# A change to a kernel

A Trainium2 kernel in raw Bass. Each change is traced through the code before it is run; then its result is given, and at the end why.

## The inputs

From the reference program:

~~~python
kernel_name = 'mk_decoder_preln_d4_seqx_r8_fec6e7'
~~~

The reference program's inputs, by name, type and shape:

~~~text
x: float32 [8, 256, 128]
ctx_1024: float32 [8, 512, 128]
mask_SxS2_bf1: bool [256, 512]
mask_BxS2_ik0: int32 [8, 512]
L0_attn_w_qkv: float32 [128, 3072]
L0_attn_w_out: float32 [1024, 128]
L0_attn_b_out: float32 [128]
L0_xattn_Wq: float32 [128, 128]
L0_xattn_bq: float32 [128]
L0_xattn_Wk: float32 [128, 128]
L0_xattn_bk: float32 [128]
L0_xattn_Wv: float32 [128, 128]
L0_xattn_bv: float32 [128]
L0_xattn_Wo: float32 [128, 128]
L0_xattn_bo: float32 [128]
L0_ffn_gate_w: float32 [8, 128]
L0_ffn_w13_weight: float32 [8, 512, 128]
L0_ffn_w2_weight: float32 [8, 128, 256]
L1_attn_Wq: float32 [128, 128]
L1_attn_bq: float32 [128]
L1_attn_Wk: float32 [128, 128]
L1_attn_bk: float32 [128]
L1_attn_Wv: float32 [128, 128]
L1_attn_bv: float32 [128]
L1_xattn_Wq: float32 [128, 128]
L1_xattn_bq: float32 [128]
L1_xattn_Wk: float32 [128, 128]
L1_xattn_bk: float32 [128]
L1_xattn_Wv: float32 [128, 128]
L1_xattn_bv: float32 [128]
L1_ffn_W_r: float32 [128, 128]
L1_ffn_W_k: float32 [128, 128]
L1_ffn_W_v: float32 [128, 128]
L1_ffn_mu_r: float32 [128]
L1_ffn_mu_k: float32 [128]
L2_attn_W_qkv: float32 [128, 384]
L2_attn_b_qkv: float32 [384]
L2_attn_W_proj: float32 [128, 128]
L2_attn_b_proj: float32 [128]
L2_xattn_Wq: float32 [128, 128]
L2_xattn_bq: float32 [128]
L2_xattn_Wk: float32 [128, 128]
L2_xattn_bk: float32 [128]
L2_xattn_Wv: float32 [128, 128]
L2_xattn_bv: float32 [128]
L2_xattn_Wo: float32 [128, 128]
L2_xattn_bo: float32 [128]
L2_ffn_clip_x: float32 [1]
L2_ffn_clip_down: float32 [1]
L2_ffn_w_gate: float32 [352, 128]
L2_ffn_w_up: float32 [352, 128]
L2_ffn_w_down: float32 [128, 352]
L3_attn_W_q: float32 [128, 128]
L3_attn_b_q: float32 [128]
L3_attn_W_k: float32 [128, 128]
L3_attn_b_k: float32 [128]
L3_attn_W_v: float32 [128, 128]
L3_attn_b_v: float32 [128]
L3_attn_W_o: float32 [128, 128]
L3_attn_b_o: float32 [128]
L3_xattn_Wq: float32 [128, 128]
L3_xattn_Wk: float32 [128, 128]
L3_xattn_Wv: float32 [128, 128]
L3_xattn_Wo: float32 [128, 128]
L3_xattn_Wg: float32 [128, 128]
L3_xattn_bg: float32 [128]
L3_ffn_qweights: int32 [6, 128, 128]
L3_ffn_scales: float32 [6, 128, 8]
L3_ffn_biases: float32 [6, 128]
L3_ffn_lora_a: float32 [6, 32, 128]
L3_ffn_lora_b: float32 [6, 128, 32]
L3_ffn_ln_gamma: float32 [3, 128]
L3_ffn_ln_beta: float32 [3, 128]
~~~

## The kernel

This version passes the check below. Parts that the changes do not touch are left out, as marked.

~~~python
from contextlib import ExitStack
import numpy as np
import concourse.bass as bass
from concourse import mybir
F32 = mybir.dt.float32
BF16 = mybir.dt.bfloat16
U8 = mybir.dt.uint8
I32 = mybir.dt.int32
ALU = mybir.AluOpType
ACT = mybir.ActivationFunctionType
X = mybir.AxisListType.X
ENG = mybir.EngineType
P = 128
B, S, SC, D = 8, 256, 512, 128
T = B * S
TC = B * SC
NT = 512
H, DH = 16, 8
# ... lines 19 to 34 left out
XI = XH * XDH
NE, NI = 8, 256
QI = 352
QB = (128, 128, QI - 256)
# ... lines 39 to 41 left out
    def __init__(self, ctx, nc, name):
        self.sem = ctx.enter_context(nc.semaphore(name))
        self.base = 0
    def at(self, n):
        return n + self.base
    def advance(self, n):
        self.base += n
class Signals(dict):
    def __init__(self, ctx, nc):
        self.ctx, self.nc = ctx, nc
# ... lines 52 to 54 left out
    def advance(self, **counts):
        for name, n in counts.items():
            self[name].advance(n)
class Core:
    pass
def setup(nc, ctx, io):
    c = Core()
    c.nc, c.io = nc, io
    def sb(name, shape, dt):
        return ctx.enter_context(nc.sbuf_tensor(name, shape, dt))
# ... lines 65 to 80 left out
    c.ps = ctx.enter_context(nc.psum_tensor("ps", [P, 8, NT], F32))
    c.sig = Signals(ctx, nc)
    c.q_scratch = nc.dram_tensor("q_scratch", [P, NPROD, T], BF16).ap()
    c.k_scratch = nc.dram_tensor("k_scratch", [P, NPROD, TC], BF16).ap()
    return c
ATT_W = 3 * P + P + 4 + P + P + 1
C_IDENT, C_EPS = 0, P
# ... lines 88 to 90 left out
C_MAGIC = C_SUM + 32
# ... lines 92 to 95 left out
SU = 64
# ... lines 97 to 100 left out
    def __init__(self, c, start=0):
        self.c, self.at = c, start
# ... lines 103 to 125 left out
def keep_clock(c, pe, n, bank=7, width=NT):
    for _ in range(n):
        pe.matmul(c.ps[:, bank, 0:width], c.ident_b[:, :], c.mask_b[:, 0:width], start=True, stop=True, skip_group_check=True)
def norm_variance(c, pe, square, out):
    for j in range(4):
        mm = c_matmul(pe, out[:, j:j + 1], square[:, j * P:(j + 1) * P], c.mean_w[:, 0:1])
# ... lines 132 to 134 left out
        mm = pe.transpose(out[:, j * P:(j + 1) * P], rstd[:, j:j + 1].to_broadcast([P, P]), c.ident[:, :])
# ... lines 136 to 139 left out
    def __init__(self, c, cv, mean=(0, 1, 2, 3), var=(6, 7, 6, 7), spread=(0, 1, 2, 3), padded=None, begun=False):
        self.c, self.padded = c, padded
        self.centred, self.square = cv.f32(4, NT), cv.f32(4, NT)
        self.std, self.rstd = c.small[:, 0:16], c.small[:, 16:32]
        self.mean_at, self.var_at, self.spread_at = AFTER_COMBINE if begun else mean, var, spread
        self.begun = begun
# ... lines 146 to 162 left out
    def preload(self, act):
        c = self.c
        act.activation(c.small[:, NT:NT + 1], c.consts[:, C_EPS:C_EPS + 1], ACT.Sqrt)
    def squares(self, act, t):
        g = self.c.sig
        act.wait_ge(g["ln_centred"].sem, g["ln_centred"].at(t + 1))
        act.activation(self.square[:, t, :], self.centred[:, t, :], ACT.Square).then_inc(g["ln_square"].sem, 1)
    def deviation(self, act, t):
        c, g = self.c, self.c.sig
        act.wait_ge(g["ln_var"].sem, g["ln_var"].at(t + 1))
        act.activation(self.std[:, 4 * t:4 * t + 4], c.ps[:, self.var_at[t], 0:4], ACT.Sqrt,
                       bias=c.consts[:, C_EPS:C_EPS + 1]).then_inc(g["ln_std"].sem, 1)
    def centre(self, dve, t):
        if not self.begun:
            self.begin_centre(dve, t)
# ... lines 178 to 194 left out
    def advance(self):
        self.c.sig.advance(ln_mean=4, ln_centred=4, ln_square=4, ln_var=4, ln_std=4, ln_rstd=4, ln_spread=4, ln_scaled=4)
def norm_pe(norm, pe, follow=None, arrive=None, idle_bank=None):
# ... lines 198 to 216 left out
def norm_act(norm, act, follow=None):
    norm.preload(act)
    for t in range(4):
        norm.squares(act, t)
        if t:
            norm.deviation(act, t - 1)
    if follow:
        follow(0)
    norm.deviation(act, 3)
    if follow:
        for t in range(1, 4):
            follow(t)
# ... lines 229 to 240 left out
    norm = Norm(c, Carver(c), padded=padded)
# ... lines 242 to 252 left out
class FirstLoads:
    def __init__(self, c):
        cv = Carver(c, ARENA_W - B * S - MASK_W // 4)
        self.kmask = cv.f32(B * S)[0:PAIRS, :].bitcast(I32)
        self.masks = cv.f32(MASK_W // 4).bitcast(U8)
# ... lines 258 to 260 left out
    norm = Norm(c, Carver(c))
# ... lines 262 to 272 left out
            sp.wait_ge(g["made"].sem, g["made"].at(4))
# ... lines 274 to 300 left out
                pool.memset(c.q_stack[i][:, :, :], 1.0).then_inc(g["made"].sem, 1)
                pool.memset(c.k_stack[i][:, :, :], 1.0).then_inc(g["made"].sem, 1)
            pool.wait_ge(g["cleared"].sem, g["cleared"].at(2))
            for i in range(2):
                pool.memset(c.v_pad[i][:, :, :, DH:DH + 1], 1.0).then_inc(g["made"].sem, 1)
    norm.advance()
    g.advance(x_in0=16, x_in1=16, x_in2=16, x_in3=16, consts_in=16, mean_made=1, cleared=2, made=6)
# ... lines 308 to 310 left out
    pool.tensor_scalar(c.mask_b[:, :], first.masks, -1.0, -NEG, ALU.add, ALU.mult).then_inc(g["made"].sem, 1)
    pool.tensor_scalar(c.kmask_b[:, :], first.kmask, 0.0, NEG, ALU.is_equal, ALU.mult).then_inc(g["made"].sem, 1)
def linear_attention(c):
    nc, g, ps = c.nc, c.sig, c.ps
    cv = Carver(c)
    NB = XI // P
    kexp = [cv.f32(NB, S) for _ in range(2)]
    w = cv.f32(4 * XI + 1)
    wq, wk = w[:, 0:XI], w[:, XI:2 * XI]
# ... lines 320 to 326 left out
    through = cv.f32(NB, P)
# ... lines 328 to 347 left out
    with nc.Block() as block:
# ... lines 349 to 361 left out
            pe.wait_ge(g["weights_in"].sem, g["weights_in"].at(16))
# ... lines 363 to 430 left out
                        mm.then_inc(g["through"].sem, 1)
# ... lines 432 to 442 left out
        def _(act):
            def step(it, par, front, back):
# ... lines 445 to 458 left out
                if front:
                    for u in range(4):
                        act.wait_ge(g["k_max"].sem, g["k_max"].at(s * 4 + u + 1))
                        for j in range(2):
                            blk = 2 * u + j
                            mm = act.activation(kexp[par][:, blk, :], ps[:, u % 2, j * S:(j + 1) * S], ACT.Exp,
                                                bias=kmax[par][:, blk:blk + 1], accum_out=ksum[par][:, blk:blk + 1])
# ... lines 466 to 468 left out
                        act.wait_ge(g["through"].sem, g["through"].at(b * 2 + u + 1))
# ... lines 470 to 480 left out
        def _(dve):
            def step(it, par, front, back):
# ... lines 483 to 499 left out
                def q_sum(t):
                    dve.wait_ge(g["q_exp"].sem, g["q_exp"].at(s * 2 + t + 1))
                    dve.tensor_reduce(qsum[t], heads(qtok[par][:, t, :]), X, ALU.add).then_inc(g["q_sum"].sem, 1)
# ... lines 503 to 505 left out
                    dve.reciprocal(qrec[t], qsum[t]).then_inc(g["q_recip"].sem, 1)
                if back:
# ... lines 508 to 510 left out
                    dve.reciprocal(krec, ksum[prv]).then_inc(g["k_recip"].sem, 1)
# ... lines 512 to 536 left out
    g.advance(weights_in=16, cleared=1, loaded=96, made=2)
# ... lines 538 to 543 left out
W_BV, W_BQ, W_BK, W_BO = 3 * P, 4 * P, 4 * P + 1, 4 * P + 2
# ... lines 545 to 560 left out
def load_weights(c, eng, slot, name):
    src = c.io[name]
    eng.dma_start(c.att_w[slot][:, 0:src.shape[1]], src).then_inc(c.sig[f"loaded{slot}"].sem, 16)
# ... lines 564 to 567 left out
def store_parts(c, eng, which, nk, t0, t1, sem):
    qpart, kpart = split_parts(c, nk)
    part, scratch, step = (qpart, c.q_scratch, 2 * S) if which == "q" else (kpart, c.k_scratch, 2 * nk)
    at = slice(t0 * step, t1 * step)
    for r, a, count in PRODUCTS:
        if which == "q":
            src = part[:, a, at].unsqueeze(1).to_broadcast([P, count, (t1 - t0) * step])
        else:
# ... lines 576 to 584 stand in the diff
    nc, g, ps = c.nc, c.sig, c.ps
    w = c.att_w[slot]
# ... lines 587 to 590 left out
    norm = Norm(c, Carver(c, A_REST), var=(4, 4, 4, 4), spread=(2, 3, 2, 3), begun=begun)
# ... lines 592 to 613 left out
    def sync(sp):
        load_weights(c, sp, slot, name)
# ... lines 616 to 622 left out
        sp.wait_ge(g["parts"].sem, g["parts"].at(first))
# ... lines 624 to 628 left out
    def tensor(pe):
# ... lines 630 to 636 left out
        def unit(x, u):
            n = units.index((x, u))
            if n == 0:
                pe.wait_ge(g[f"loaded{slot}"].sem, g[f"loaded{slot}"].at(16))
# ... lines 641 to 686 left out
        keep_clock(c, pe, PARTS_WAIT, bank=bank_of(kind, n))
    def scalar(act):
        def second(n):
            x, u = units[n]
            part = qpart if x == "q" else kpart
            act.wait_ge(g["rest"].sem, g["rest"].at(n + 1))
            act.activation(part[:, 1, u * NT:(u + 1) * NT], rest[:, n % 4, :], ACT.Identity).then_inc(g["part1"].sem, 1)
        def unit(x, u):
            n = units.index((x, u))
            part, bias = (qpart, W_BQ) if x == "q" else (kpart, W_BK)
            act.wait_ge(g["qk_proj"].sem, g["qk_proj"].at(n + 1))
            act.activation(part[:, 0, u * NT:(u + 1) * NT], ps[:, bank_of("rest", n), :], ACT.Identity,
                           bias=w[:, bias:bias + 1]).then_inc(g["part0"].sem, 1)
# ... lines 700 to 729 left out
    def vector(dve):
        bv = w[:, W_BV:W_BV + P].unsqueeze(1)
        def subtract(x, u):
            n = units.index((x, u))
            part, bias = (qpart, W_BQ) if x == "q" else (kpart, W_BK)
            if n >= 4:
                dve.wait_ge(g["parts"].sem, g["parts"].at(n - 3))
# ... lines 737 to 739 left out
        def values(u):
# ... lines 741 to 775 left out
    def gpsimd(pool):
        for n, (x, u) in enumerate(units):
            part, s = qpart if x == "q" else kpart, slice(u * NT, (u + 1) * NT)
            pool.wait_ge(g["part1"].sem, g["part1"].at(n + 1))
            pool.tensor_tensor(part[:, 2, s], rest[:, n % 4, :], part[:, 1, s], ALU.subtract).then_inc(g["parts"].sem, 1)
    def advance():
        norm.advance()
        n = len(units)
        g.advance(qk_proj=n, v_proj=nv, part0=n, rest=n, part1=n, parts=n, v_kept=nv, stored_first=2 * STORES)
        g[f"loaded{slot}"].advance(16)
        if from_ctx:
            g.advance(**{f"ctx_in{t}": 16 for t in TS})
        if gated:
            g.advance(gate_in=4, gate_out=4)
    return Program(sync, tensor, scalar, vector, gpsimd, advance, len(units), nv, norm)
def load_stacks(c, sp, par, hf, q_at, k_at, nk, key_mask_at=None):
    sem = c.sig[f"stacked{par}{hf}"].sem
    prs = slice(HALF * hf, HALF * hf + HALF)
    for e in range(2):
        for stack, scratch, at, m in ((c.q_stack, c.q_scratch, q_at, S), (c.k_stack, c.k_scratch, k_at, nk)):
# ... lines 796 to 800 left out
class AttendBuffers:
    def __init__(self, c, wide):
        sm = c.small
        self.summed = fold(c.arena[:, A_SUMMED:A_V], (GROUPS, T))
        self.vt = fold(c.arena[:, A_V:A_REST], (TC // P, P))
        cv = Carver(c, A_REST)
        self.probs = [cv.f32(2 * NT if wide else NT) for _ in range(8)]
        self.maxrow = [c.max_rows[:, i * S:i * S + S] for i in range(2)]
        self.junk = [sm[:, at:at + NT // 2].bitcast(BF16) for at in (352, 656)]
        self.mx = [fold(sm[:, 32 * i:32 * i + 32], (2, 2, 2, HALF)) for i in range(2)]
        self.m3 = [fold(sm[:, 64 + 48 * i:64 + 48 * i + 48], (2, 2, HALF, 3)) for i in range(2)]
        self.nm = [fold(sm[:, 160 + 32 * i:192 + 32 * i], (2, 2, 2, HALF)) for i in range(2)]
        self.parts = [fold(sm[:, 288 + 32 * i:320 + 32 * i].bitcast(BF16), (2, 2, 2, 2, HALF)) for i in range(2)]
        self.ones = sm[:, 640:640 + HALF]
        if wide:
            self.maxrow = [c.max_rows[:, i * S:i * S + S] for i in range(GROUPS)]
            self.mx, self.nm = ([fold(sm[:, at + 32 * i:at + 32 * i + 32], (GROUPS, 2, 2, 2)) for i in range(2)] for at in (0, 160))
            self.parts = [fold(sm[:, 288 + 32 * i:320 + 32 * i].bitcast(BF16), (GROUPS, 2, 2, 2, 2)) for i in range(2)]
def attend_steps(nc, engine, body, unrolled=False):
# ... lines 820 to 830 left out
def attend_transfers(c, buf, sp, nk, key_mask, made):
# ... lines 832 to 845 left out
    early = nk == S
    if early:
        place(0, 0)
    sp.wait_ge(g["parts"].sem, g["parts"].at(made.parts))
# ... lines 850 to 871 left out
def attend_split(c, buf, dve, s, hf, par):
    g = c.sig
    n = buf.nm[par][:, hf, :, :, :].rearrange("p e t r -> p t e r")
    part = buf.parts[par][:, hf, :, :, :, :]
# ... lines 876 to 907 left out
        mm = pe.transpose(turned_max(c, hf)[:, t * P:(t + 1) * P],
                          buf.parts[par][:, hf, t, :, :, :].rearrange("p e a r -> p (e a r)"), c.ident_b[:, :])
    mm.then_inc(g["turned"].sem, 1)
# ... lines 911 to 913 left out
    act.wait_ge(g["turned"].sem, g["turned"].at(s * 2 + hf + 1))
# ... lines 915 to 972 left out
    part = buf.parts[par][:, q, :, :, :, :]
# ... lines 974 to 1007 left out
        mm = pe.transpose(wide_turned(c, q)[:, t * P:(t + 1) * P],
                          buf.parts[par][:, q, t, :, :, :].rearrange("p e a r -> p (e a r)"), c.ident_b[:, :])
    mm.then_inc(g["turned"].sem, 1)
# ... lines 1011 to 1013 left out
    act.wait_ge(g["turned"].sem, g["turned"].at(s * GROUPS + q + 1))
# ... lines 1015 to 1018 left out
    nc, g, ps = c.nc, c.sig, c.ps
# ... lines 1020 to 1023 left out
    scale = DH ** -0.5
# ... lines 1025 to 1119 left out
        act.wait_ge(g["parts"].sem, g["parts"].at(made.parts))
# ... lines 1121 to 1150 left out
    def vector(dve):
        def step(s):
            par = s % 2
            for n in range(NSCORE):
                i, t = n // 2, n % 2
                q, e, r = i // 4, i % 2, i // 2 % 2
                out = buf.mx[par][:, q, e, t, r:r + 1]
                dve.wait_ge(g["scores"].sem, g["scores"].at(s * NSCORE + n + 1))
                if masked:
                    dve.tensor_tensor_reduce(buf.junk[t], ps[:, t, :], c.mask_b[:, M_X + t * SC:M_X + (t + 1) * SC], 1.0, FLOOR,
                                             op0=ALU.add, op1=ALU.max, accum_out=out).then_inc(g["maxed"].sem, 1)
                else:
                    dve.tensor_reduce(out, ps[:, t, :], X, ALU.max).then_inc(g["maxed"].sem, 1)
                if n % 8 == 7:
                    dve.wait_ge(g["maxed"].sem, g["maxed"].at(s * NSCORE + n + 1))
                    dve.tensor_scalar(buf.nm[par][:, q, :, :, :], buf.mx[par][:, q, :, :, :], FLOOR, -1.0, ALU.max, ALU.mult)\
                       .then_inc(g["row_max"].sem, 1)
        for s in range(B):
            step(s)
    def advance():
        if masked:
            g["half_masked"].advance(2 * H * B)
        attend_advance(c, NSCORE, LOADS, GROUPS)
    return Program(sync, tensor, scalar, vector, gpsimd, advance)
def attend_advance(c, nscore, loads, turns=2):
    c.sig.advance(row_max=turns * B, cleared=int(turns > 2), scores=nscore * B, stored_q=STORES, stored_k1=STORES, stored_k2=STORES, stored_k3=STORES, maxed=nscore * B, negmax=turns * B, turned=turns * B, turned_out=turns * B,
                  logits=H * B, probs=H * B, summed=GROUPS * B, summed_out0=2 * B, summed_out1=2 * B, v_padded=B, max_rounded=turns * B,
                  **{f"max_placed{q}": 32 * B for q in range(turns)},
                  **{f"stacked{i}{j}": 16 * loads * B // 2 for i in range(2) for j in range(2)})
def attend_short(c, key_mask, made, gated=False):
    nc, g, ps = c.nc, c.sig, c.ps
# ... lines 1182 to 1185 left out
    scale = DH ** -0.5
# ... lines 1187 to 1326 left out
    def advance():
        g["over_blocks"].advance(4 * B)
        g["masked"].advance(H * B)
        attend_advance(c, NSCORE, LOADS)
# ... lines 1331 to 1333 left out
def shift_attention(c, slot, name):
    nc, g, ps = c.nc, c.sig, c.ps
    w = c.att_w[slot]
    W_OUT, BIAS = 3 * P, 4 * P
# ... lines 1338 to 1346 left out
    norm = Norm(c, Carver(c, norm_at))
    sm = c.small
    top, total, part = (fold(sm[:, 64 * i:64 * i + 64], (2, SU // 2)) for i in (1, 2, 3))
    NU = S // SU
    SB, ZB = 4, 6
    scale = DH ** -0.5
# ... lines 1353 to 1365 left out
        at = PAD + SU * u - 2 * o
# ... lines 1367 to 1373 left out
    with nc.Block() as block:
# ... lines 1375 to 1492 left out
        def _(act):
            def keep(t):
                if t == 0:
                    act.wait_ge(g[f"loaded{slot}"].sem, g[f"loaded{slot}"].at(16))
                for n in range(3):
# ... lines 1498 to 1500 left out
                    act.activation(out, ps[:, 4 + m % 2, :].rearrange("p (b s) -> p b s", b=2), ACT.Identity,
                                   bias=w[:, BIAS + n:BIAS + n + 1]).then_inc(g["qkv_kept"].sem, 1)
            norm_act(norm, act, keep)
            act.activation(c.small[:, 648:649], c.consts[:, C_EPS:C_EPS + 1], ACT.Exp)
            for u in range(NU):
                act.wait_ge(g["less_max"].sem, g["less_max"].at(u + 1))
                e = soft[u % 2][:, 0:1 + 2 * npairs(u), :]
                act.activation(e, e, ACT.Exp, scale=scale).then_inc(g["probs"].sem, 1)
        @block.vector
        def _(dve):
# ... lines 1511 to 1519 left out
            def less_max(u):
# ... lines 1521 to 1523 left out
                dve.tensor_reduce(top, sc.rearrange("p h o n -> p h n o"), X, ALU.max).then_inc(g["max_raw"].sem, 1)
# ... lines 1525 to 1530 left out
            def divide(u):
# ... lines 1532 to 1535 left out
                dve.tensor_reduce(tot, e.rearrange("p o m -> p m o"), X, ALU.add).then_inc(g["summed"].sem, 1)
                dve.wait_ge(g["summed"].sem, g["summed"].at(u + 1))
                dve.reciprocal(rec, tot).then_inc(g["recip"].sem, 1)
# ... lines 1539 to 1586 left out
    norm.advance()
    g.advance(cleared=3, picks=4, qkv_kept=12, qkv_proj=12, scores=NU, pool_products=pool_products[-1],
# ... lines 1589 to 1595 stand in the diff
    cv = Carver(c, A_V)
    num, out, recip = cv.f32(NTI, NT), cv.f32(NTI, NT), cv.f32(S)
# ... lines 1598 to 1605 left out
    def tensor(pe):
# ... lines 1607 to 1623 left out
        for h in range(2):
            for t in TS:
                r = slice(32 * t, 32 * t + 32)
# ... lines 1627 to 1636 left out
        begin_mean(pe, NTI - 1)
    def scalar(act):
# ... lines 1639 to 1644 stand in the diff
            dve.wait_ge(g["out_proj"].sem, g["out_proj"].at(t + 1))
            xt = c.xT[:, t * NT:(t + 1) * NT]
# ... lines 1647 to 1649 left out
        if guard:
            dve.tensor_scalar(recip, ps[:, 0, 0:S], 1e-30, None, ALU.max).then_inc(g["den_fixed"].sem, 1)
            dve.wait_ge(g["den_fixed"].sem, g["den_fixed"].at(1))
# ... lines 1653 to 1658 stand in the diff
            dve.tensor_tensor(out[:, t, :], ps[:, SPREAD[t], :], num[:, t, :], ALU.mult).then_inc(g["quotient"].sem, 1)
            if t:
# ... lines 1661 to 1666 left out
    def gpsimd(pool):
        if gated:
# ... lines 1669 to 1671 left out
    def advance():
        g.advance(den=1, den_recip=1, num=NTI, num_kept=NTI, den_spread=NTI, quotient=NTI, out_proj=NTI, added=NTI)
        if gated:
            g.advance(num_gated=NTI)
        if guard:
            g.advance(den_fixed=1)
    return Program(None, tensor, scalar, vector, gpsimd, advance)
TURN_COLS = 5 + 2 * B
class TurnedWeights:
    def __init__(self, c):
        cv = Carver(c, ARENA_W - 2 * B * P)
        self.turned = cv.f32(2, B, P)
        cv = Carver(c, ARENA_W - 2 * B * P - 4 * B * P - 5 * P)
        self.table = cv.f32(2, B, P)
        self.other = cv.f32(2, B, P)
        self.raw = cv.f32(5, P)
        self.cols = c.small[:, 704:704 + TURN_COLS]
        self.bias = [c.small[:, 736 + B * i:736 + B * i + B] for i in range(4)]
# ... lines 1690 to 1694 left out
def turn_product(c, pool, n):
# ... lines 1696 to 1699 left out
    pool.tensor_tensor(tw.turned[:, n, :, :], raw, tw.table[:, 0, :, :], ALU.mult).then_inc(g["turn_made"].sem, 1)
    pool.tensor_tensor(tw.bias[n], col, tw.cols[:, 5:5 + B], ALU.mult).then_inc(g["turn_made"].sem, 1)
def turn_swapped(c, pool, n):
# ... lines 1703 to 1705 left out
    pool.tensor_tensor(tw.bias[2 + n], col, tw.cols[:, 5 + B:5 + 2 * B], ALU.mult).then_inc(g["turn_made"].sem, 1)
def turn_sum(c, pool, n):
    g, tw = c.sig, TurnedWeights(c)
    pool.wait_ge(g["turn_made"].sem, g["turn_made"].at(8))
    pool.tensor_tensor(tw.turned[:, n, :, :], tw.turned[:, n, :, :], tw.other[:, n, :, :], ALU.add).then_inc(g["turn_made"].sem, 1)
    pool.tensor_tensor(tw.bias[n], tw.bias[n], tw.bias[2 + n], ALU.add).then_inc(g["turn_made"].sem, 1)
def batch_attention(c):
    nc, g, ps = c.nc, c.sig, c.ps
# ... lines 1714 to 1723 left out
    norm = Norm(c, Carver(c, norm_at))
    sm = c.small
    top, total, part = (sm[:, 64 * i:64 * i + 64] for i in (1, 2, 3))
    NU = S // SU
    SB, OB = 4, 6
    scale = 1.0 / np.sqrt(DH)
    ADDED = 2
    def products(eng, u, p):
        at = slice(SU * u, SU * (u + 1))
# ... lines 1733 to 1919 left out
    g.advance(turn_in=48, turn_made=12, cleared=2, qkv_kept=20, qkv_proj=12, scores=NU,
              pool_products=NU * (NP - 1), dve_products=NU, weighted=2 * NU * NP, added=ADDED * NU, less_max=NU, normed=NU,
              spread=2 * NU, residual=NU, out_proj=NU, probs=NU, max_raw=NU, summed=2 * NU, recip=NU)
def wide_head_attention(c, slot):
    nc, g, ps = c.nc, c.sig, c.ps
# ... lines 1925 to 1997 left out
                        mm.then_inc(g["turned"].sem, 1)
# ... lines 1999 to 2030 left out
                        act.wait_ge(g["turned"].sem, g["turned"].at(b * 2 + t + 1))
# ... lines 2032 to 2069 left out
    g.advance(staged=B, q_proj=B, k_proj=B, v_proj=B, q_kept=B, k_kept=B, v_kept=B, normed=2 * B, turned=2 * B,
              turned_out=2 * B, probs=2 * B, scores=2 * B, residual=B, summed=B, max_raw=2 * B, maxed=2 * B, recip=2 * B,
              src_in0=16 * B // 2, src_in1=16 * B // 2)
    g[f"loaded{slot}"].advance(16)
NTI = T // NT
def tiles(nc, engine, body):
    body(0)
    with nc.Fori(1, NTI, 1, engines=[engine]) as t:
        body(t)
LAG = 17
# ... lines 2080 to 2092 left out
def experts(c):
# ... lines 2094 to 2100 left out
    early = Carver(c, (LAG - 1) * NT)
# ... lines 2102 to 2118 left out
    def slot(u):
# ... lines 2120 to 2126 left out
    def tensor(pe):
# ... lines 2128 to 2163 left out
        def down(u):
            t, n = u // U, u % U
            pe.wait_ge(g["act_made"].sem, g["act_made"].at(u + 1))
            if n == 0 and t >= 2:
                pe.wait_ge(g["residual"].sem, g["residual"].at(t - 1))
            pe.matmul(ps[:, 6 + t % 2, :], w2[:, n * P:(n + 1) * P], slot(u), start=(n == 0), stop=(n == U - 1),
                      skip_group_check=True).then_inc(g["down"].sem, 1)
# ... lines 2171 to 2181 left out
    def scalar(act):
        def silu(u):
            act.wait_ge(g["gate"].sem, g["gate"].at(u + 1))
            if u >= RING_UNITS:
                act.wait_ge(g["down"].sem, g["down"].at(u - RING_UNITS + 1))
            act.activation(slot(u), ps[:, 2 + u % 2, :], ACT.Silu).then_inc(g["silu"].sem, 1)
        def keep_share(p):
            act.wait_ge(g["share_in"].sem, g["share_in"].at(p + 1))
            if p >= 2:
                act.wait_ge(g["act_made"].sem, g["act_made"].at(2 * p - 2))
            act.activation(share_e[p % 2], ps[:, p % 2, :], ACT.Identity).then_inc(g["share_out"].sem, 1)
        norm_act(norm, act)
        act.activation(c.small[:, NT:NT + 1], c.consts[:, C_EPS:C_EPS + 1], ACT.Exp)
        act.wait_ge(g["maxed"].sem, g["maxed"].at(1))
        act.activation(e, lg, ACT.Exp).then_inc(g["probs"].sem, 1)
        for u in range(N + LAG):
            v = u - LAG
            if u < N:
                silu(u)
            if v >= -SPREAD_LEAD and (v + SPREAD_LEAD) % 2 == 0 and v + SPREAD_LEAD < N:
                keep_share((v + SPREAD_LEAD) // 2)
    def vector(dve):
        made, done = [0], [0]
        def link(mm):
            made[0] += 1
            mm.then_inc(g["route_chain"].sem, 1)
            dve.wait_ge(g["route_chain"].sem, g["route_chain"].at(made[0]))
        def wide(v, n=NE):
            return v.to_broadcast([P, TT, n])
        def gated():
# ... lines 2212 to 2290 left out
    def advance():
        norm.advance()
        g.advance(weights_in=16, experts_in=16, late_in=32, scores=1, shares=1, shares_kept=2, turned=1, maxed=1, probs=1, made=3, compared=2 * 3 + 2 * (NE - 1),
                  route_chain=links[0], share_in=N // 2, share_out=N // 2, gate=N, up=N, silu=N, gated=N, act_made=N, down=N, residual=NTI)
    return Program(sync, tensor, scalar, vector, gpsimd, advance, norm=norm)
def token_shift_ffn(c):
# ... lines 2297 to 2309 left out
    with nc.Block() as block:
# ... lines 2311 to 2363 left out
        def _(pe):
# ... lines 2365 to 2371 left out
            def down(t):
                pe.wait_ge(g["k_square"].sem, g["k_square"].at(t + 1))
                pe.matmul(ps[:, t, :], w[:, 2 * P:3 * P], k2[:, t, :], start=True, stop=True).then_inc(g["down"].sem, 1)
# ... lines 2375 to 2396 left out
    g.advance(weights_in=16, cleared=1, shift_step=NTI, k_relu=NTI, k_square=NTI, mixed=2 * NTI, down=NTI, r_out=NTI,
              gated=NTI, k_proj=NTI, q_proj=NTI)
NL = 6
NB = NL // 2
LORA_W = (NL + NB) * P + NL + 2 * NB
class LoraWeights:
    def __init__(self, c, cv):
        self.c = c
        self.wT = fold(c.lora[:, 0:NL * P], (NL, P))
        self.up_shift = fold(c.lora[:, NL * P:(NL + NB) * P], (NB, P))
        self.cols = c.lora[:, (NL + NB) * P:LORA_W]
        self.qw, self.wf = cv.f32(NL * P), cv.f32(NL * P)
        self.qs, self.centring = cv.f32(NL * P // LG), cv.f32(P)
        self.lab, self.turned_up, self.up_b = cv.f32(2, NL * P), cv.f32(NB, LR), cv.f32(NB, P)
# ... lines 2411 to 2424 left out
    def centre(self, dve):
        c, g = self.c, self.c.sig
        dve.tensor_tensor(self.centring, c.ident[:, :], c.mean_w[:, :], ALU.subtract).then_inc(g["centring"].sem, 1)
# ... lines 2428 to 2435 left out
    def keep_shift(self, act, bank):
        c, g = self.c, self.c.sig
        act.wait_ge(g["lora_centred"].sem, g["lora_centred"].at(1))
        act.activation(self.up_shift.rearrange("p a n -> p (a n)"), c.ps[:, bank, 0:NB * P], ACT.Identity).then_inc(g["lora_kept"].sem, 1)
        act.activation(self.up_b[0:LR, :, :].rearrange("p a n -> p (a n)"), c.ps[0:LR, bank + 1, 0:NB * P], ACT.Identity)\
           .then_inc(g["lora_kept"].sem, 1)
    def turn(self, pe, n, bank):
# ... lines 2443 to 2446 left out
        for i in (2 * n, 2 * n + 1):
            out = c.ps[:, bank, i % 2 * P:(i % 2 + 1) * P]
            w, up = slice(i * P, (i + 1) * P), i % 2 == 0
# ... lines 2450 to 2452 left out
    def keep(self, act, n, bank):
        c, g = self.c, self.c.sig
        act.wait_ge(g["lora_turned"].sem, g["lora_turned"].at(n + 1))
        act.activation(self.wT[:, 2 * n:2 * n + 2, :].rearrange("p a n -> p (a n)"), c.ps[:, bank, 0:2 * P], ACT.Identity)
    def advance(self):
        self.c.sig.advance(late_in=32, lora_in=48, dequant=2, centring=1, lora_centred=1, lora_kept=2, lora_turned=3)
def quantised_ffn(c):
# ... lines 2460 to 2462 left out
    QN = len(QB)
    U, N = QN, QN * NTI
    h = cv.f32(QN, T)
    cv.at = A_REST + S
    w, wr = cv.f32(3, QN * P), cv.f32(3, QN * P)
    wq, wT = cv.bf16(3, QN * P), cv.bf16(3, QN * P)
    xr = cv.f32(T)
    xq = cv.bf16(T)
    hq = cv.bf16(QN, T)
    clip = cv.f32(2)
    sm = c.small
    wmax, wscale, wrec = sm[:, 40:47], sm[:, 48:55], sm[:, 56:63]
    sig, amax = sm[:, 64:66], sm[:, 68:71]
    top, scale, rec = sm[:, 72:74], sm[:, 74:76], sm[:, 76:78]
    up_scale, down_scale = sm[:, 80:86], sm[:, 86:87]
    hmax = sm[:, 88:88 + NTI + 1]
    lora = LoraWeights(c, cv)
    magic = c.consts[:, C_MAGIC:C_MAGIC + 1]
    made = [0]
    def unit(v, u):
# ... lines 2483 to 2497 stand in the diff
            pe.wait_ge(g["x_max"].sem, g["x_max"].at(n))
            for k in range(n):
                mm = pe.transpose(ps[:, 7, k * P:(k + 1) * P], amax[:, col + k:col + k + 1].to_broadcast([P, P]), c.ident[:, :])
            mm.then_inc(g["max_turned"].sem, 1)
        def gate_up(u):
# ... lines 2503 to 2508 left out
            pe.matmul(ps[:, n, :], wT[:, 0, n * P:(n + 1) * P], x, start=True, stop=True).then_inc(g["gate"].sem, 1)
            if t:
                pe.wait_ge(g["gated"].sem, g["gated"].at(u - U + 1))
            pe.matmul(ps[:, U + n, :], wT[:, 1, n * P:(n + 1) * P], x, start=True, stop=True).then_inc(g["up"].sem, 1)
        def down(t):
            for n in range(U):
                if n:
                    pe.wait_ge(g["quantised"].sem, g["quantised"].at(NTI + (U - 1) * t + n))
                else:
                    pe.wait_ge(g["h_topped"].sem, g["h_topped"].at(t + 1))
# ... lines 2519 to 2574 stand in the diff
            silu(u)
        lora.keep_shift(act, 6)
        act.wait_ge(g["scaled"].sem, g["scaled"].at(2))
        for u in range(N):
            act.activation(unit(h, u), unit(h, u), ACT.Identity, scale=rec[:, 1:2], bias=magic).then_inc(g["rounded"].sem, 1)
# ... lines 2580 to 2602 stand in the diff
               .then_inc(g["lifted"].sem, 1)
        def top_x(t):
            dve.wait_ge(g["lifted"].sem, g["lifted"].at(t + 1))
            dve.tensor_scalar(norm.tile(xq, t), norm.tile(xq, t), 127.0, None, ALU.min).then_inc(g["quantised"].sem, 1)
        def gated(u):
# ... lines 2608 to 2610 left out
            dve.scalar_tensor_tensor(unit(h, u), ps[:, n, :], up_scale[:, n:n + 1], unit(h, u), ALU.mult, ALU.mult)\
               .then_inc(g["gated"].sem, 1)
        def tile_max(col, t, n0, n1):
            dve.wait_ge(g["gated"].sem, g["gated"].at(U * t + n1))
            dve.tensor_reduce(hmax[:, col:col + 1], h[:, n0:n1, t * NT:(t + 1) * NT], mybir.AxisListType.XY, ALU.max, apply_absolute_value=True)\
# ... lines 2616 to 2622 left out
        def residual(t):
            dve.wait_ge(g["down"].sem, g["down"].at(t + 1))
# ... lines 2625 to 2641 stand in the diff
                norm.invert(dve, t + 2)
            norm.scale(dve, t)
            if t == 0:
                dve.wait_ge(g["ln_scaled"].sem, g["ln_scaled"].at(1))
# ... lines 2646 to 2657 stand in the diff
        top_x(1)
        for u in range(N):
# ... lines 2660 to 2662 left out
            gated(u)
            if u % U == 0 and u:
                tile_max(u // U - 1, u // U - 1, 0, U)
            if u == N - 1:
                tile_max(NTI - 1, NTI - 1, 0, U - 1)
# ... lines 2668 to 2674 stand in the diff
                lift(t * U + n)
                if n > 1:
# ... lines 2677 to 2682 left out
    def gpsimd(pool):
        for i in range(3):
            pool.wait_ge(g["w_rounded"].sem, g["w_rounded"].at(i + 1))
            pool.tensor_scalar(part(wr, i), part(wr, i), MAGIC - 128.0, MAGIC + 127.0, ALU.max, ALU.min).then_inc(g["made"].sem, 1)
            pool.wait_ge(g["made"].sem, g["made"].at(i + 1))
            pool.tensor_scalar(part(wq, i), part(wr, i), MAGIC, None, ALU.subtract).then_inc(g["w_quant"].sem, 1)
        lora.dequantise(pool)
        for t in range(NTI):
            pool.wait_ge(g["lifted"].sem, g["lifted"].at(NTI + t * U + 1))
            pool.tensor_scalar(unit(hq, t * U), unit(hq, t * U), 127.0, None, ALU.min).then_inc(g["h_topped"].sem, 1)
# ... lines 2693 to 2702 stand in the diff
    norm = Norm(c, cv, begun=True)
    y, z, act_out = cv.f32(4, NT), cv.f32(4, NT), cv.f32(4, NT)
    wT, up_shift = fold(c.lora[:, 0:NL * P], (NL, P)), fold(c.lora[:, NL * P:(NL + NB) * P], (NB, P))
    cols = c.lora[:, (NL + NB) * P:LORA_W]
# ... lines 2707 to 2717 left out
    def tensor(pe):
        def up(blk, t):
# ... lines 2720 to 2723 left out
            for ch in range(4):
                mm = c_matmul(pe, ps[:, t, ch * P:(ch + 1) * P], c.xn[:, t * NT + ch * P:t * NT + (ch + 1) * P], wT[:, 2 * blk, :])
# ... lines 2726 to 2731 left out
        def down(blk, t):
            pe.wait_ge(g["silu"].sem, g["silu"].at(NTI * blk + t + 1))
            pe.matmul(ps[:, t, :], wT[:, 2 * blk + 1, :], act_out[:, t, :], start=True, stop=True).then_inc(g["down"].sem, 1)
        norm_pe(norm, pe, follow=lambda t: up(0, t))
# ... lines 2736 to 2746 left out
    def scalar(act):
        norm_act(norm, act)
        for blk in range(NB):
            n = NTI * blk
            for t in TS:
                act.wait_ge(g["y_kept"].sem, g["y_kept"].at(n + t + 1))
                for ch in range(4):
                    mm = act.activation(chunk(act_out, t, ch), chunk(y, t, ch), ACT.Square, accum_out=ssq[:, 4 * t + ch:4 * t + ch + 1])
                mm.then_inc(g["ln_square"].sem, 1)
                if t % 2:
                    act.wait_ge(g["ln_square"].sem, g["ln_square"].at(NTI + n + t + 1))
                    act.activation(half(dev, t // 2), half(ssq, t // 2), ACT.Sqrt, bias=c.consts[:, C_EPS:C_EPS + 1],
                                   scale=1.0 / D).then_inc(g["ln_std"].sem, 1)
            act.activation(c.small[:, NT:NT + 1], c.consts[:, C_EPS:C_EPS + 1], ACT.Gelu)
            for t in TS:
                act.wait_ge(g["z_turned"].sem, g["z_turned"].at(n + t + 1))
                act.activation(act_out[:, t, :], ps[:, 4 + t, :], ACT.Gelu, scale=cols[:, NL + blk:NL + blk + 1],
                               bias=cols[:, NL + NB + blk:NL + NB + 1 + blk]).then_inc(g["silu"].sem, 1)
            if blk < NB - 1:
                norm.preload(act)
    def vector(dve):
# ... lines 2768 to 2771 left out
        def residual(blk, t):
            dve.wait_ge(g["down"].sem, g["down"].at(NTI * blk + t + 1))
# ... lines 2774 to 2781 left out
        for blk in range(NB):
            for i in range(2):
                dve.wait_ge(g["ln_std"].sem, g["ln_std"].at(NTI + 2 * blk + i + 1))
                dve.reciprocal(half(inv, i), half(dev, i)).then_inc(g["ln_rstd"].sem, 1)
# ... lines 2786 to 2796 left out
    def gpsimd(pool):
        for t in TS:
            pool.wait_ge(g["residual"].sem, g["residual"].at(NTI * (NB - 2) + t + 1))
            pool.tensor_tensor(norm.tile(c.xT, t), norm.tile(c.xT, t), norm.tile(c.xn, t), ALU.add).then_inc(g["summed"].sem, 1)
    def advance():
        norm.advance()
# ... lines 2803 to 2808 left out
def narrow_attention(c, slot, name, ctx_keys=0, mask=None, key_mask=False, begun=False, gated=False):
# ... lines 2810 to 2817 left out
    def scalar(act):
        made.scalar(act)
        attend.scalar(act)
    def vector(dve):
        made.vector(dve)
        attend.vector(dve)
# ... lines 2824 to 2826 left out
    def advance():
        made.advance()
        attend.advance()
    return Program(sync, tensor, scalar, vector, gpsimd, advance, norm=made.norm)
def run(c, stage):
    with c.nc.Block() as block:
# ... lines 2833 to 2844 left out
        @block.gpsimd
        def _(pool):
# ... lines 2847 to 2853 stand in the diff
    def scalar(act):
        end.scalar(act)
        follow.scalar(act)
    def vector(dve):
        end.vector(dve)
        follow.vector(dve)
    def gpsimd(pool):
        end.gpsimd(pool)
        follow.gpsimd(pool)
    def advance():
        end.advance()
        follow.advance()
    run(c, Program(follow.sync, tensor, scalar, vector, gpsimd, advance))
def decoder(nc, io):
    with ExitStack() as ctx:
# ... lines 2869 to 2881 left out
        combine_into(c, 1, narrow_attention(c, 0, "w_l3x", ctx_keys=S, key_mask=True, begun=True, gated=True))
        combine_into(c, 0, lora_ffn(c), guard=True, gated=True)
def turned(a):
# ... lines 2885 to 3006 left out
~~~

## The check

Each version is built for the chip and then run in the instruction-level simulator with its race detector on. The run must end, and the outputs must be finite and agree with the reference within bounds. A version can fail by a data race, a semaphore race, a deadlock, NaN or inf, wrong values, a read of memory that it has not written, or a refusal by the build. The simulator fills memory that was never written with NaN and refuses most reads of bytes that still belong to an earlier tile.

## Change 1, to the kernel above

~~~diff
--- before.py
+++ after.py
@@ -576,9 +576,9 @@
             src = part[:, 0:count, at]
         eng.dma_start(scratch[:, r:r + count, at], src).then_inc(sem, 16)
 class Program:
-    def __init__(self, sync, tensor, scalar, vector, gpsimd, advance, parts=0, values=0, norm=None):
+    def __init__(self, sync, tensor, scalar, vector, gpsimd, advance, parts=0, values=0, norm=None, early=None):
         self.sync, self.tensor, self.scalar, self.vector, self.gpsimd = sync, tensor, scalar, vector, gpsimd
-        self.advance, self.parts, self.values, self.norm = advance, parts, values, norm
+        self.advance, self.parts, self.values, self.norm, self.early = advance, parts, values, norm, early
 def gate_tiles(c):
     return Carver(c, A_GATE).f32(T // NT, NT)
 def project(c, slot, name, nk, from_ctx, key_mask, begun=False, gated=False):
@@ -1589,7 +1589,7 @@
               dve_products=dve_products[-1], weighted=weighted[NU], added=added[NU], less_max=NU, normed=NU, own_weighted=NU,
               own_spread=NU, spread=2 * NU, residual=NU, out_proj=NU, probs=NU, max_raw=NU, summed=NU, recip=NU)
     g[f"loaded{slot}"].advance(16)
-def combine(c, slot, norm, guard=False, gated=False):
+def combine(c, slot, norm, guard=False, gated=False, early=None):
     nc, g, ps = c.nc, c.sig, c.ps
     w = c.att_w[slot]
     summed = fold(c.arena[:, A_SUMMED:A_V], (GROUPS, T))
@@ -1639,6 +1639,8 @@
         for t in TS:
             act.wait_ge(g["num"].sem, g["num"].at(t + 1))
             act.activation(num[:, t, :], ps[:, 1 + t % 2, :], ACT.Identity).then_inc(g["num_kept"].sem, 1)
+        if early:
+            early.scalar(act)
     def vector(dve):
         ready = g["num_gated" if gated else "num_kept"]
         def add(t):
@@ -1653,6 +1655,8 @@
             dve.reciprocal(recip, recip).then_inc(g["den_recip"].sem, 1)
         else:
             dve.reciprocal(recip, ps[:, 0, 0:S]).then_inc(g["den_recip"].sem, 1)
+        if early:
+            early.vector(dve)
         for t in TS:
             dve.wait_ge(ready.sem, ready.at(t + 1))
             dve.wait_ge(g["den_spread"].sem, g["den_spread"].at(t + 1))
@@ -2483,15 +2487,39 @@
         return v[:, u % U, u // U * NT:(u // U + 1) * NT]
     def part(v, i):
         return v[:, i, :]
+    def turned_weights(i):
+        at = S * (i // 2)
+        return ps[:, 4 + i % 2, at:at + S].bitcast(BF16)[:, 0:QN * P]
     def sync(sp):
         sp.dma_start(w, c.io["w_quant"]).then_inc(g["weights_in"].sem, 16)
         sp.dma_start(clip, c.io["clips"]).then_inc(g["weights_in"].sem, 16)
         lora.load(sp)
+    def round_weights(act):
+        act.wait_ge(g["w_scaled"].sem, g["w_scaled"].at(1))
+        for i in range(2):
+            for a in range(QN):
+                s = slice(a * P, (a + 1) * P)
+                mm = act.activation(wr[:, i, s], w[:, i, s], ACT.Identity, scale=wrec[:, QN * i + a:QN * i + a + 1], bias=magic)
+            mm.then_inc(g["w_rounded"].sem, 1)
+        act.activation(part(wr, 2), part(w, 2), ACT.Identity, scale=wrec[:, 2 * NB:2 * NB + 1], bias=magic)\
+           .then_inc(g["w_rounded"].sem, 1)
+    def link(dve, mm):
+        made[0] += 1
+        mm.then_inc(g["quant_chain"].sem, 1)
+        dve.wait_ge(g["quant_chain"].sem, g["quant_chain"].at(made[0]))
+    def weight_scales(dve):
+        dve.wait_ge(g["weights_in"].sem, g["weights_in"].at(32))
+        for i in range(2):
+            dve.tensor_reduce(wmax[:, QN * i:QN * (i + 1)], part(w, i).rearrange("p (a n) -> p a n", a=QN), X, ALU.max,
+                              apply_absolute_value=True)
+        link(dve, dve.tensor_reduce(wmax[:, 2 * NB:2 * NB + 1], part(w, 2), X, ALU.max, apply_absolute_value=True))
+        link(dve, dve.tensor_scalar(wscale, wmax, 1.0 / 127, 1e-30, ALU.mult, ALU.max))
+        dve.reciprocal(wrec, wscale).then_inc(g["w_scaled"].sem, 1)
     def tensor(pe):
         def turn_weights_of(i):
             pe.wait_ge(g["w_quant"].sem, g["w_quant"].at(i + 1))
             for a in range(QN):
-                mm = pe.transpose(ps[:, 4 + i, :].bitcast(BF16)[:, a * P:(a + 1) * P], wq[:, i, a * P:(a + 1) * P],
+                mm = pe.transpose(turned_weights(i)[:, a * P:(a + 1) * P], wq[:, i, a * P:(a + 1) * P],
                                   c.ident_b[:, :])
             mm.then_inc(g["turned"].sem, 1)
         def spread_max(col, n):
@@ -2519,56 +2547,40 @@
                 mm = pe.matmul(ps[:, t, :], wT[:, 2, n * P:(n + 1) * P], unit(hq, t * U + n), start=(n == 0), stop=(n == U - 1))
             mm.then_inc(g["down"].sem, 1)
         norm_pe(norm, pe)
-        turn_weights_of(0)
-        turn_weights_of(1)
+        for i in range(3):
+            turn_weights_of(i)
         spread_max(0, 2)
-        turn_weights_of(2)
-        keep_clock(c, pe, 6, bank=0)
-        pe.wait_ge(g["weights_kept"].sem, g["weights_kept"].at(2))
+        keep_clock(c, pe, 5, bank=0)
+        pe.wait_ge(g["weights_kept"].sem, g["weights_kept"].at(3))
         for u in range(N):
             gate_up(u)
-        pe.wait_ge(g["w_down_kept"].sem, g["w_down_kept"].at(1))
         lora.turn_shift(pe, 6)
         pe.wait_ge(g["x_max"].sem, g["x_max"].at(3))
         pe.wait_ge(g["lora_kept"].sem, g["lora_kept"].at(2))
         pe.transpose(ps[:, 7, 0:P], amax[:, 2:3].to_broadcast([P, P]), c.ident[:, :]).then_inc(g["max_turned"].sem, 1)
         for t in range(NTI):
-            down(t)
             if t < NTI - 1:
                 lora.turn(pe, t, 4 + t)
+            down(t)
     def scalar(act):
-        def round_weights(i):
-            act.wait_ge(g["w_scaled"].sem, g["w_scaled"].at(1))
-            if i < 2:
-                for a in range(QN):
-                    s = slice(a * P, (a + 1) * P)
-                    mm = act.activation(wr[:, i, s], w[:, i, s], ACT.Identity, scale=wrec[:, QN * i + a:QN * i + a + 1], bias=magic)
-            else:
-                mm = act.activation(part(wr, 2), part(w, 2), ACT.Identity, scale=wrec[:, 2 * NB:2 * NB + 1], bias=magic)
-            mm.then_inc(g["w_rounded"].sem, 1)
         def round_x(t):
             act.activation(norm.tile(xr, t), norm.tile(c.xn, t), ACT.Identity, scale=rec[:, 0:1], bias=magic)\
                .then_inc(g["rounded"].sem, 1)
         def silu(u):
             act.wait_ge(g["gate"].sem, g["gate"].at(u + 1))
             act.activation(unit(h, u), ps[:, u % U, :], ACT.Silu, scale=up_scale[:, u % U:u % U + 1]).then_inc(g["silu"].sem, 1)
-        norm.preload(act)
-        for t in range(NTI):
-            norm.squares(act, t)
-            if t:
-                norm.deviation(act, t - 1)
-        round_weights(0)
-        norm.deviation(act, 3)
-        round_weights(1)
-        round_weights(2)
+        def keep_weights(i):
+            act.wait_ge(g["turned"].sem, g["turned"].at(i + 1))
+            act.activation(part(wT, i), turned_weights(i), ACT.Identity).then_inc(g["weights_kept"].sem, 1)
+        norm_act(norm, act)
         act.wait_ge(g["weights_in"].sem, g["weights_in"].at(32))
         act.activation(sig, clip, ACT.Sigmoid).then_inc(g["clip_sig"].sem, 1)
         act.activation(c.small[:, NT:NT + 1], c.consts[:, C_EPS:C_EPS + 1], ACT.Silu)
+        for i in range(3):
+            keep_weights(i)
         act.wait_ge(g["scaled"].sem, g["scaled"].at(1))
         round_x(0)
         round_x(1)
-        act.wait_ge(g["turned"].sem, g["turned"].at(3))
-        act.activation(part(wT, 2), ps[:, 6, :].bitcast(BF16)[:, 0:QN * P], ACT.Identity).then_inc(g["w_down_kept"].sem, 1)
         for u in range(N):
             if u in (0, U):
                 round_x(2 + u // U)
@@ -2580,23 +2592,11 @@
         for n in range(NB):
             lora.keep(act, n, 4 + n)
     def vector(dve):
-        def link(mm):
-            made[0] += 1
-            mm.then_inc(g["quant_chain"].sem, 1)
-            dve.wait_ge(g["quant_chain"].sem, g["quant_chain"].at(made[0]))
-        def weight_max(i):
-            if i < 2:
-                return dve.tensor_reduce(wmax[:, QN * i:QN * (i + 1)], part(w, i).rearrange("p (a n) -> p a n", a=QN), X, ALU.max,
-                                         apply_absolute_value=True)
-            return dve.tensor_reduce(wmax[:, 2 * NB:2 * NB + 1], part(w, 2), X, ALU.max, apply_absolute_value=True)
         def tensor_scale(i, n):
             dve.wait_ge(g["max_turned"].sem, g["max_turned"].at(i + 1))
-            link(dve.tensor_reduce(top[:, i:i + 1], ps[:, 7, 0:n * P], X, ALU.max))
-            link(dve.tensor_scalar(scale[:, i:i + 1], top[:, i:i + 1], sig[:, i:i + 1], 1.0 / 127, ALU.mult, ALU.mult))
+            link(dve, dve.tensor_reduce(top[:, i:i + 1], ps[:, 7, 0:n * P], X, ALU.max))
+            link(dve, dve.tensor_scalar(scale[:, i:i + 1], top[:, i:i + 1], sig[:, i:i + 1], 1.0 / 127, ALU.mult, ALU.mult))
             return dve.reciprocal(rec[:, i:i + 1], scale[:, i:i + 1])
-        def keep_weights(i):
-            dve.wait_ge(g["turned"].sem, g["turned"].at(i + 1))
-            dve.tensor_copy(part(wT, i), ps[:, 4 + i, :].bitcast(BF16)[:, 0:QN * P]).then_inc(g["weights_kept"].sem, 1)
         def lift_x(t):
             dve.wait_ge(g["rounded"].sem, g["rounded"].at(t + 1))
             dve.tensor_scalar(norm.tile(xq, t), norm.tile(xr, t), MAGIC - 128.0, MAGIC, ALU.max, ALU.subtract)\
@@ -2625,17 +2625,8 @@
             xt = norm.tile(c.xT, t)
             dve.scalar_tensor_tensor(xt, ps[:, t, :], down_scale, xt, ALU.mult, ALU.add).then_inc(g["residual"].sem, 1)
         lora.centre(dve)
-        for t in range(3):
-            norm.centre(dve, t)
-        dve.wait_ge(g["weights_in"].sem, g["weights_in"].at(32))
-        weight_max(0)
         norm.invert(dve, 0)
-        norm.centre(dve, 3)
         norm.invert(dve, 1)
-        weight_max(1)
-        link(weight_max(2))
-        link(dve.tensor_scalar(wscale, wmax, 1.0 / 127, 1e-30, ALU.mult, ALU.max))
-        dve.reciprocal(wrec, wscale).then_inc(g["w_scaled"].sem, 1)
         dve.wait_ge(g["ln_centred"].sem, g["ln_centred"].at(4))
         for t in range(NTI):
             if t < 2:
@@ -2646,12 +2637,10 @@
                 dve.tensor_reduce(amax[:, 0:1], norm.tile(c.xn, 0), X, ALU.max, apply_absolute_value=True).then_inc(g["x_max"].sem, 1)
         dve.wait_ge(g["ln_scaled"].sem, g["ln_scaled"].at(4))
         dve.tensor_reduce(amax[:, 1:2], c.xn[:, NT:], X, ALU.max, apply_absolute_value=True).then_inc(g["x_max"].sem, 1)
-        keep_weights(0)
-        keep_weights(1)
         dve.wait_ge(g["clip_sig"].sem, g["clip_sig"].at(1))
         tensor_scale(0, 2).then_inc(g["scaled"].sem, 1)
         dve.wait_ge(g["w_scaled"].sem, g["w_scaled"].at(1))
-        link(dve.tensor_scalar(up_scale, wscale[:, 0:6], scale[:, 0:1], None, ALU.mult))
+        link(dve, dve.tensor_scalar(up_scale, wscale[:, 0:6], scale[:, 0:1], None, ALU.mult))
         lift_x(0)
         top_x(0)
         lift_x(1)
@@ -2668,7 +2657,7 @@
                 tile_max(NTI, NTI - 1, U - 1, U)
         dve.wait_ge(g["h_max"].sem, g["h_max"].at(NTI + 1))
         dve.tensor_reduce(amax[:, 2:3], hmax, X, ALU.max).then_inc(g["x_max"].sem, 1)
-        link(tensor_scale(1, 1))
+        link(dve, tensor_scale(1, 1))
         dve.tensor_scalar(down_scale, wscale[:, 6:7], scale[:, 1:2], None, ALU.mult).then_inc(g["scaled"].sem, 1)
         for t in range(NTI):
             for n in range(U):
@@ -2693,10 +2682,10 @@
     def advance():
         norm.advance()
         lora.advance()
-        g.advance(quant_chain=made[0], weights_in=32, w_scaled=1, w_rounded=3, made=3, w_quant=3, turned=3, weights_kept=2, w_down_kept=1,
+        g.advance(quant_chain=made[0], weights_in=32, w_scaled=1, w_rounded=3, made=3, w_quant=3, turned=3, weights_kept=3,
                   clip_sig=1, x_max=3, max_turned=2, scaled=2, rounded=NTI + N, lifted=NTI + N, quantised=NTI + (U - 1) * NTI,
                   gate=N, up=N, silu=N, gated=N, h_max=NTI + 1, h_topped=NTI, down=NTI, residual=NTI)
-    return Program(sync, tensor, scalar, vector, gpsimd, advance, norm=norm)
+    return Program(sync, tensor, scalar, vector, gpsimd, advance, norm=norm, early=Program(None, None, round_weights, weight_scales, None, None))
 def lora_ffn(c):
     nc, g, ps = c.nc, c.sig, c.ps
     cv = Carver(c)
@@ -2847,7 +2836,7 @@
             stage.gpsimd(pool)
     stage.advance()
 def combine_into(c, slot, follow, **how):
-    end = combine(c, slot, follow.norm, **how)
+    end = combine(c, slot, follow.norm, early=follow.early, **how)
     def tensor(pe):
         end.tensor(pe)
         follow.tensor(pe)
~~~

### Trace

1. Hunks in order.
- a. `Program` gains the field `early`.
- b. `combine` gains the parameter `early`.
- c. `combine.scalar` calls `early.scalar(act)` after the `num_kept` loop.
- d. `combine.vector` calls `early.vector(dve)` after the `den_recip` reciprocal, before the quotient loop.
- e. New at `quantised_ffn` level: `turned_weights(i)` (PSUM banks 4, 5), `round_weights` (`w`, `wrec` to `wr`; `w_scaled`, `w_rounded`), `link(dve, mm)` (`quant_chain`), `weight_scales` (`w` to `wmax`, `wscale`, `wrec`; `weights_in`). The transposes target `turned_weights(i)`.
- f. PE: three turns before `spread_max(0, 2)`, `keep_clock` 5, waits `weights_kept` 3, drops the `w_down_kept` wait, `lora.turn` before `down(t)`. ACT: `norm_act`, then `keep_weights(0..2)` into `wT`.
- g. DVE: `keep_weights` and `weight_max` leave, `link` takes `dve`.
- h. DVE: `norm.centre` calls and the weight-scale chain leave.
- i. to k. `keep_weights` calls removed, `link` calls given `dve`.
- l. `advance`: `weights_kept=3`, `w_down_kept` gone, `early` Program returned.
- m. `combine_into` passes `follow.early`.

2. Placement of `turned_weights(i)`, with S = 256, QN = 3, P = 128.
- i = 0: `at` = 0, bank 4, fp32 columns 0:256, as bf16 512 elements cut to 0:384, bytes 0 to 768.
- i = 1: bank 5, bytes 0 to 768.
- i = 2: `at` = 256, bank 4, bytes 1024 to 1792.
All fit in 2 KiB, start on 4-byte boundaries and have even runs of 128. The old code put i = 2 in bank 6. Now i = 0 and i = 2 share bank 4 on all 128 partitions.

3. PE and ACT on bank 4. PE order after `norm_pe`:
- `wait w_quant 1`, three transposes into bank 4, `turned` to 1.
- `wait w_quant 2`, bank 5, `turned` to 2.
- `wait w_quant 3`, bank 4 bytes 1024 onward, `turned` to 3.

ACT: `keep_weights(0)` does `act.wait_ge(g["turned"].sem, g["turned"].at(1))` and reads bank 4 bytes 0 to 768. Does anything order that read against the third turn? `turn_weights_of(2)` waits only on `w_quant` 3, which Pool raises after `w_rounded` 3, and ACT raised that earlier in `combine`. The PE wait on `weights_kept` 3 comes after the third turn. ACT waits for `turned` 1 only, not 3. So a TensorE write and a ScalarE read of bank 4, same quadrants, are unordered. The Trainium skill, "PSUM — Partial Sum Buffer", states that two engines on one bank and quadrant collide even at disjoint columns, and that guards go by bank rather than address. This is a bank conflict in the printed lines.

4. How close the two accesses come. ACT runs `norm.deviation(act, 3)`, the Sigmoid with a table change and the Silu preload before `keep_weights(0)`. PE may finish the third turn first if Pool's six `tensor_scalar` ops are done. That is timing, not ordering: no increment of PE after the third turn is waited for by ACT before the read. The `ln_var` wait of `deviation(3)` covers a `norm_pe` matmul issued before all turns. The missing edge holds on every schedule.

5. Banks 4 and 5 before the first turn. `combine` uses `ps[:, SPREAD[t], :]`, and a begun `Norm` takes its mean banks from `AFTER_COMBINE`; both constants are left out. The first two turns stand directly after `norm_pe` as before and use the same banks and bytes, so those add no new access. The third turn leaves bank 6, which removes one use there.

6. Early DVE work. `weight_scales` waits `weights_in` 32. The block runs `follow.sync`, which issues two DMAs of +16 with no wait printed before them, so 32 means both landed. The bases in `at()` are not advanced until `stage.advance()`, so the early closures see the same values. The three reductions end in `link` (`quant_chain` 1), then `wscale` with `link` (2), then the reciprocal raises `w_scaled` to 1. This is the chain of the old code. `made[0]` is counted at trace time, all on DVE, and `advance` reads its final value. `wmax` is `sm[:, 40:47]`, `wscale` 48:55, `wrec` 56:63; the `std` and `rstd` of `Norm` use 0:32. The printed `combine` buffers `num`, `out` and `recip` come from `Carver(c, A_V)`, not from `small`, so no overlap appears.

7. Early ACT work. `round_weights` waits `w_scaled` 1, which DVE raises before its quotient loop. DVE reaches it after `den` and the weights DMA, neither of which needs ACT beyond the earlier `num_kept` loop. No cycle forms. It reads `w` through the chain DMA, DVE wait, `w_scaled`. It writes `wr`, placed after `w` from `cv.at = A_REST + S`. Could `wr` overlap `num`, `out` or `recip`? Those take 2048 + 2048 + 256 words from `A_V`. `vt` spans (4096 / 128) × 128 = 4096 words from `A_V` to `A_REST`, so `recip` ends at `A_REST + 256 = A_REST + S`, just where `w` starts. Pool's `wq` writes follow `wr` and are clear too. The norm's own Carver in this stage and `A_GATE` are left out. `w_rounded` is raised three times, matching `advance`.

8. Removed `norm.centre` calls. `centre` calls `begin_centre` only `if not self.begun`; the body of `begin_centre` is left out, as is the `Norm` construction in `quantised_ffn`. `combine` receives `follow.norm` and prints `begin_mean(pe, NTI - 1)`. The printed lines do not decide whether `ln_centred` still reaches 4. The removed block also carried the `weights_in` wait, which moved into `weight_scales`.

9. `weights_kept`. ACT raises it three times, PE waits for 3 before `gate_up`, `advance` is 3. This wait covers `wT[:, 2]` for `down` and replaces `w_down_kept`. It also orders the ACT reads of banks 4 and 5 before the `up` matmuls into banks `U + n` = 3, 4, 5. Bank 6 no longer holds weights, so `lora.turn_shift(pe, 6)` loses nothing. `keep_weights` precedes the `scaled` wait on ACT and needs only `turned`; `spread_max` needs `x_max` from DVE, which needs `ln_std` from `norm_act`, already issued. No deadlock here. ScalarE reading bf16 from PSUM into SBUF is legal.

10. `lora.turn(pe, t, 4 + t)` before `down(t)`. Trips: t = 0 bank 4, t = 1 bank 5, t = 2 bank 6, t = 3 none. The last readers of banks 4 and 5 are the DVE `gated` ops. PE has waited `x_max` 3, raised after `h_max` 5, whose last `tile_max` waits `gated` at 12. Bank 6 readers are covered by `lora_kept` 2. ACT's `lora.keep` waits `lora_turned` n + 1 and reads bank 4 + n while PE writes banks 5, 6 or 0 to 3. The move is ordered.

11. Other stages pass `early=None`, and `if early:` skips both calls.

12. Weighing. Counts agree and no cycle appears in the printed lines; step 8 rests on unseen code. The one fault shown is step 3: the ACT read of bank 4 after `turned` 1 is unordered against the third group of transposes into the same bank. The byte ranges are disjoint, so a pass remains possible if the conflict is noticed only on actual overlap in time. The forecast is a data race by PSUM bank conflict on bank 4.

Verdict before the run: it fails with a data race (chance of passing: 36 in 100).

### Result

The version failed with a data race.

~~~text
PsumBankConflict: PSUM bank conflict (core 0): Activation READ(ps) and the earlier PE WRITE(ps) both use PSUM bank 4, partitions 0-31, and nothing orders them: the earlier instruction is PE instruction #5190 and engine Activation is only synchronized with PE instructions through #5184.
Prior Instruction I-11015 :  PE Matmult out=[dt.bfloat16@ps_set+4864:[[8192, 128], [1, 128]]] in=[dt.bfloat16@ident_b_set:[[128, 128], [1, 128]], dt.bfloat16@arena_set+30720:[[53248, 128], [1, 128]]] start_tensor_calc=True stop_tensor_calc=True is_transpose=True tile_size=(128, 128) tile_position=(0, 0)  update:S[turned]++1
Current Instruction I-11159 : ACT Activation wait:S[turned]>=82 out=[dt.bfloat16@arena_set+30848:[[53248, 128], [1, 384]]] in=[dt.bfloat16@ps_set+4096:[[8192, 128], [1, 384]], 0, 1, 0] func=ActivationFunctionType.Identity  update:S[weights_kept]++1
~~~

## Trying a fix

Step 3 found this fault. The Activation is `keep_weights(0)`: its `turned` wait (82) covers PE only through #5184, the last transpose of the first turn, while PE #5190 is the last of the third, also in bank 4. The read must be ordered after that turn; bank 6 may likely still serve the norm.

~~~diff
--- before.py
+++ after.py
@@ -2571,5 +2571,5 @@
             act.activation(unit(h, u), ps[:, u % U, :], ACT.Silu, scale=up_scale[:, u % U:u % U + 1]).then_inc(g["silu"].sem, 1)
         def keep_weights(i):
-            act.wait_ge(g["turned"].sem, g["turned"].at(i + 1))
+            act.wait_ge(g["turned"].sem, g["turned"].at(3))
             act.activation(part(wT, i), turned_weights(i), ACT.Identity).then_inc(g["weights_kept"].sem, 1)
         norm_act(norm, act)
~~~

With `turned` at 3 before the first copy, all nine transposes precede every ScalarE read of banks 4 and 5, and `weights_kept` 3 still guards the next PE writes. The turns stand behind `norm_pe`, whose ACT part `norm_act` is issued before `keep_weights`, and need Pool's `w_quant` 3, fed by `w_rounded` 3 from the earlier `combine`, so no cycle forms, and no count changes. The risk left is a hidden fault in later moved lines, such as `lora.turn`, whose body is left out. A pass is likely. Chance of passing: 85 in 100.

The patched version passed the check.

The run confirms the missing order on bank 4; the patched version was not run on a chip. The patch cures the fault and keeps the packing, but neither of the first two copies can now run during the third turn; for the first copy that overlap was the fault itself, while the second reads bank 5. `turned_weights` is another place to mend: the third turn back in bank 6. That bank 6 may serve the norm is a guess at left-out lines. "every ScalarE read of banks 4 and 5" holds for the reads in `keep_weights` and those after them; whether the earlier `deviation` reads use these banks rests on the `Norm` construction in `quantised_ffn`, which is left out.

## Why change 1 failed

The rule is in the message and in the Trainium skill, "PSUM — Partial Sum Buffer": two engines need ordering per bank and quadrant, even at disjoint columns. Before the change the third turn went to bank 6, apart from the first two, and ACT read it after `turned` 3.

On a chip, an overlap in time raises a collision error and can corrupt the read; whether the two overlap there is not run.

The trace in hindsight. Steps 2 and 3 decided it, and both hold. Step 1 miscounts: it letters thirteen hunks where the diff has twelve, since "i. to k." covers two hunks, not three.

The doubt in step 12 is settled: the message reports "nothing orders them", so missing order suffices, as step 4 argued. Steps 5 and 8, and the end of step 7, rested on left-out lines (`SPREAD`, `AFTER_COMBINE`, the body of `begin_centre`, `A_GATE`). The patched version differs from the failing one only in the count that `keep_weights` waits for, so the removed `norm.centre` calls and the early work pass the check as part of it.

To carry over. When a change packs two TensorE outputs into one PSUM bank at different columns, check that each ScalarE or VectorE read or write of that bank is ordered against every TensorE write to it in the same 32-partition quadrants, not only against the write of its own columns.
